# A change to a kernel

A Trainium2 kernel in raw Bass. Each change is traced through the code before it is run; then its result is given, and at the end why.

## The inputs

From the reference program:

~~~python
kernel_name = 'mk_xattn_ffn_d1_seqx_r8_4f8848'
~~~

The reference program's inputs, by name, type and shape:

~~~text
x: float32 [4, 256, 256]
ctx_1024: float32 [4, 256, 128]
L0_xattn_in_proj_w: float32 [256, 128]
L0_xattn_conv_w: float32 [256, 4]
L0_xattn_conv_b: float32 [256]
L0_xattn_x_proj_w: float32 [40, 256]
L0_xattn_dt_proj_w: float32 [256, 8]
L0_xattn_dt_proj_b: float32 [256]
L0_xattn_A_log: float32 [256, 16]
L0_xattn_D: float32 [256]
L0_ffn_sw1: float32 [2, 256, 176]
L0_ffn_sb1: float32 [2, 176]
L0_ffn_sw2: float32 [2, 176, 256]
L0_ffn_sb2: float32 [2, 256]
L0_ffn_rw1: float32 [32, 256, 176]
L0_ffn_rb1: float32 [32, 176]
L0_ffn_rw2: float32 [32, 176, 256]
L0_ffn_rb2: float32 [32, 256]
L0_ffn_router_w: float32 [256, 32]
L0_ffn_router_b: float32 [32]
~~~

## The kernel

This version passes the check below. Lines that stand in the diff are not repeated here, as marked.

~~~python
from contextlib import ExitStack
# ... lines 2 to 7 stand in the diff
AX = mybir.AxisListType
P = 128
B, L, DX = 4, 256, 256
DC_IN = 128
# ... lines 12 to 25 stand in the diff
                  ("alog", KD * NS), ("dd", KD), ("rw", KD * NR), ("rb", NR), ("b1", NT), ("ident", P)):
# ... lines 27 to 37 stand in the diff
            return ctx.enter_context(nc.sbuf_tensor(name, shape, dt))
        def ps(name, shape, dt=F32):
# ... lines 40 to 53 stand in the diff
        xbc = pv("xbc").rearrange("p (k m) -> p k m", k=KD)
        xdt = pv("xdt").rearrange("p (k m) -> p k m", k=KD)
        cw = pv("cw").rearrange("p (k m) -> p k m", k=KD)
        rw = pv("rw").rearrange("p (k m) -> p k m", k=KD)
        dtw = small[0:DR, 0:DX]
        b2x = small[:, DX:2 * DX]
        identb = sb("identb", [P, P], BF16)
# ... lines 61 to 97 stand in the diff
        sink = sb("sink", [P, 1])
        rep = sb("rep", [P, 2, NR + 2])
        ex = sb("ex", [P, 2, NR])
        mask = sb("mask", [P, 2, NR])
        em = sb("em", [P, 2, NR])
        sm = sb("sm", [P, 2])
        rsm = sb("rsm", [P, 2])
# ... lines 105 to 115 stand in the diff
        bb = ps("bb", [P, 2, L])
        cc = ps("cc", [P, 2, L])
        misc = ps("misc", [P, 2, L])
# ... lines 119 to 133 stand in the diff
            def __init__(self, eng, s):
                self.eng, self.s, self.n, self.per, self.base = eng, s, 0, 0, 0
            def start(self, b):
                if self.per == 0 and self.n:
                    self.per = self.n
                assert self.per == 0 or self.n == self.per
                self.n, self.base = 0, b * self.per
            def did(self, ins):
                ins.then_inc(self.s, 1)
                self.n += 1
            def wait(self):
                self.eng.wait_ge(self.s, self.base + self.n)
            def then(self, ins):
                self.did(ins)
                self.wait()
        def run(eng, ffn_pair, ffn_end, step):
            for name, _ in STEPS:
# ... lines 151 to 205 stand in the diff
                    if c == 0:
# ... lines 207 to 222 stand in the diff
                    pe.wait_ge(S["x1_done"], b + 1)
                    for k in range(KD):
                        mm = pe.matmul(misc[:, 0, :], meanw[:], x1[:, b % 2, k, :], start=k == 0, stop=k == KD - 1)
                    mm.then_inc(S["mean_done"], 1)
                elif name == "var":
                    pe.wait_ge(S["sq_done"], b + 1)
                    for k in range(KD):
                        mm = pe.matmul(misc[:, 0, :], meanw[:], sq[:, k, :], start=k == 0, stop=k == KD - 1)
                    mm.then_inc(S["var_done"], 1)
                elif name == "logits":
                    pe.wait_ge(S["xs_done"], b + 1)
                    for t in range(2):
                        for k in range(KD):
                            mm = pe.matmul(misc[:, t, 0:NR], xs[:, k, t * P:(t + 1) * P], rw[:, k, :],
                                           start=k == 0, stop=k == KD - 1)
                    mm.then_inc(S["logits_done"], 1)
                elif name == "turn":
                    pe.wait_ge(S["g3_done"], b + 1)
                    for t in range(2):
                        pe.transpose(miscb[0:3 * NR, t * P:(t + 1) * P],
                                     g3[:, t].rearrange("p a b -> p (a b)"), identb[:])
                    for t in range(2):
                        mm = pe.transpose(misc[0:NR + NSH, 1, t * P:(t + 1) * P], g34[:, t, :], ident)
                    mm.then_inc(S["turned"], 1)
            def second_layer(b, p):
# ... lines 248 to 275 stand in the diff
            run(pe, pair, lambda b: second_layer(b, NP - 1), step)
        @block.scalar
        def _(act):
            me = Steps(act, act_step)
# ... lines 280 to 309 stand in the diff
                            act.wait_ge(S["scan_done"], (b * NC + c - 1) * KD + k + 1)
                        for j in range(2):
                            n = k * NS + 2 * c + j
# ... lines 313 to 328 stand in the diff
                        ins = act.activation(ex[:, t, :], lg[:, t, 0:NR], ACT.Exp, bias=nm[:, t:t + 1])
# ... lines 330 to 346 stand in the diff
            dve.memset(g34[:], 1.0 / NSH).then_inc(S["stored"], 16)
            dve.wait_ge(ld_par, 32)
            dve.tensor_copy(identb[:], ident).then_inc(const_done, 1)
            dve.wait_ge(aexp_done, 1)
            dve.tensor_scalar(aneg[:], aneg[:], -1.0, None, ALU.mult).then_inc(aneg_done, 1)
            def step(name, b):
                if name == "xin":
# ... lines 354 to 411 stand in the diff
                    me.did(dve.tensor_tensor(sz[:], zz[:], rec[:], ALU.mult))
                elif type(name) is tuple:
                    c = name[1]
# ... lines 415 to 420 stand in the diff
                                                du[:, k:k + 1, :].broadcast_to([P, 2, L]), ALU.mult)
                    ins.then_inc(S["bu_done"], 1)
                    dve.wait_ge(S["bu_done"], g + 1)
                    for k in range(KD):
                        dve.wait_ge(S["da_ready"], g * KD + k + 1)
                        for j in range(2):
                            one = slice(j * L, (j + 1) * L)
                            ins = dve.tensor_tensor_scan(bu[:, k, one], dA[:, k, one], bu[:, k, one], 0.0, ALU.mult,
                                                         ALU.add)
                        ins.then_inc(S["scan_done"], 1)
# ... lines 431 to 519 stand in the diff
    import concourse.bacc as bacc
    from concourse.bass_utils import run_bass_kernel_spmd
    def get(n):
        return np.asarray(inputs[n])
    def halves(a):
        return a.reshape((KD, P) + a.shape[1:]).swapaxes(0, 1)
    x = get("x")
    xa = {k: get("L0_xattn_" + k) for k in ("in_proj_w", "conv_w", "conv_b", "x_proj_w", "dt_proj_w", "dt_proj_b",
                                            "A_log", "D")}
# ... lines 529 to 546 stand in the diff
        par[:, PAR[name][0]:PAR[name][1]] = a.reshape(P, -1)
    put("win", xa["in_proj_w"].T)
    put("xbc", np.concatenate([xp[:, :, DR:]] * 3, axis=2))
    put("xdt", xp[:, :, :DR])
    put("cw", halves(xa["conv_w"]))
    put("cb", halves(xa["conv_b"]))
    put("dtb", halves(xa["dt_proj_b"]))
    put("alog", halves(xa["A_log"]))
    put("dd", halves(xa["D"]))
    put("rw", halves(ff["router_w"]))
    put("rb", np.broadcast_to(ff["router_b"], (P, NR)))
    put("b1", b1.reshape(NT, P).T)
    put("ident", np.eye(P, dtype=f32))
    small = np.zeros((NR + NSH, 2 * DX), f32)
    small[:DR, :DX] = xa["dt_proj_w"].T
    small[:NR, DX:] = ff["rb2"]
    small[NR:, DX:] = ff["sb2"]
# ... lines 564 to 582 stand in the diff
    r = run_bass_kernel_spmd(nc, [arrays], core_ids=[0])
    o = r.results[0]["out_0"]
    return np.ascontiguousarray(o.transpose(2, 3, 1, 0).reshape(B, L, DX))
~~~

## The check

Each version is built for the chip and then run in the instruction-level simulator with its race detector on. The run must end, and the outputs must be finite and agree with the reference within bounds. A version can fail by a data race, a semaphore race, a deadlock, NaN or inf, wrong values, a read of memory that it has not written, or a refusal by the build. The simulator fills memory that was never written with NaN and refuses most reads of bytes that still belong to an earlier tile. The race detector takes semaphore waits and drains, with what follows from them, as order. Queue order serves between TensorE's matmuls and transposes, except in the row-tile case below; on another engine it does not order a compute instruction's write after an earlier compute instruction's read, whatever the distance. It also counts as data races, when nothing orders them, two engines on one PSUM bank and 32-partition quadrant, reads included; two matmuls from different row tiles of one tiling mode into one bank and quadrant; and two Pool instructions in which different Q7 cores both read or both write the same 16 partitions, the cores being counted from each operand's start partition. A wait on an engine's compute instruction covers its earlier compute instructions. Most reads of SBUF or PSUM bytes last written under another tensor's name are refused, padding included.

## Change 1, to the kernel above

~~~diff
--- before.py
+++ after.py
@@ -2,6 +2,7 @@
 import concourse.bass as bass
 from concourse import mybir
 F32 = mybir.dt.float32
+F32R = mybir.dt.float32r
 BF16 = mybir.dt.bfloat16
 ALU = mybir.AluOpType
 ACT = mybir.ActivationFunctionType
@@ -12,14 +13,17 @@
 KD = DX // P
 NS, DR, KC = 16, 8, 4
 NR, NSH, HID, TOPK = 32, 2, 176, 6
+NT_S = -(-NSH * HID // P)
 NT_R = NR * HID // P
-NT = -(-(NR + NSH) * HID // P)
-NP = (NT + 1) // 2
+NT = NT_S + NT_R
+PAIRS = [[0, 1], [2]] + [[t, t + 1] for t in range(NT_S, NT, 2)]
+NP = len(PAIRS)
 NC = NS // 2
 EPS = 1e-5
 LOWEST = -3.0e38
 HUGE = 3.0e38
 WCH = 4
+NW = -(-NT // WCH)
 PAR = {}
 _at = 0
 for _name, _n in (("win", DX), ("xbc", KD * 3 * 2 * NS), ("xdt", KD * DR), ("cw", KD * KC), ("cb", KD), ("dtb", KD),
@@ -27,11 +31,12 @@
     PAR[_name] = (_at, _at + _n)
     _at += _n
 NPAR = _at
-STEPS = [("xin", 0), ("conv", 0), ("u", 1), ("xdbl", 2), ("split", 2), ("dt", 3), ("delta", 3), ("zgate", 4)]
-STEPS += [(("chunk", c), 4 + (c * 14) // 8) for c in range(NC)]
-STEPS += [("x1", 18), ("mean", 19), ("centre", 19), ("var", 20), ("norm", 20), ("logits", 21), ("gates", 21),
-          ("turn", 23)]
-def xattn_ffn_kernel(nc: bass.Bass, xT_d, xr_d, ctx_d, par_d, small_d, wall_d, selg_d, selbc_d, out_d):
+STEPS = [("xin", 0), ("conv", 0), ("u", 1), ("xdbl", 2), ("split", 2), ("dt", 3), ("stats", 3), ("delta", 4)]
+STEPS += [(("chunk", c), 5 + (c * 14) // 8) for c in range(NC)]
+STEPS.insert([n for n, _ in STEPS].index(("chunk", 3)), ("zgate", 9))
+STEPS += [("x1", 19), ("mean", 20), ("centre", 20), ("var", 21), ("norm", 21), ("logits", 22)]
+OWN_STEPS = [("gates", 0), ("turn", 1)]
+def xattn_ffn_kernel(nc: bass.Bass, xT_d, xr_d, ctx_d, par_d, small_d, w1_d, w2_d, selg_d, selbc_d, out_d):
     ctx = ExitStack()
     with ctx:
         def sb(name, shape, dt=F32):
@@ -40,14 +45,16 @@
             return ctx.enter_context(nc.psum_tensor(name, shape, dt))
         def sem(name):
             return ctx.enter_context(nc.semaphore(name))
-        xT = sb("xT", [P, KD, B, L])
-        xr = sb("xr", [P, KD, B, DX])
+        xT = sb("xT", [P, KD, L])
+        xr = sb("xr", [P, KD, DX])
         ctxT = sb("ctxT", [P, B, L])
         par = sb("par", [P, NPAR])
         small = sb("small", [NR + NSH, 2 * DX])
-        wall = sb("wall", [P, NT, 4 * P])
+        w1h = sb("w1h", [P, NT, KD * P], F32R)
+        w1l = sb("w1l", [P, NT, KD * P], F32R)
+        w2 = sb("w2", [P, NT, DX])
         selg = sb("selg", [3 * NR, NT_R, P], BF16)
-        selbc = sb("selbc", [3 * 2 * NS, 2 * NS, P], BF16)
+        selbc = sb("selbc", [3 * 2 * NS, 2 * NS], BF16)
         def pv(name):
             return par[:, PAR[name][0]:PAR[name][1]]
         win, cb, dtb, dd, rb, b1, ident = (pv(n) for n in ("win", "cb", "dtb", "dd", "rb", "b1", "ident"))
@@ -61,37 +68,30 @@
         meanw = sb("meanw", [P, P])
         aneg = sb("aneg", [P, KD * NS])
         epsc = sb("epsc", [P, 1])
-        st6 = sb("st6", [P, KD * B, 6])
-        mv = sb("mv", [P, KD, B, 2])
-        rs1 = sb("rs1", [P, KD, B, 1])
-        t1 = sb("t1", [P, KD, B, 1])
+        st6 = sb("st6", [P, KD, 6])
+        mv = sb("mv", [P, KD, 2])
+        rs1 = sb("rs1", [P, KD])
+        nb1 = sb("nb1", [P, KD])
         cv = sb("cv", [P, KD, L])
         e1 = sb("e1", [P, KD, L])
         rec = sb("rec", [P, KD, L])
         u = sb("u", [P, KD, L])
-        bcx = sb("bcx", [96, L])
-        bcr = sb("bcr", [96, L])
-        bcm = sb("bcm", [96, L], BF16)
         bcs = sb("bcs", [96, L], BF16)
-        dtl = sb("dtl", [DR, L])
-        v, sp = rec, e1
         delta = sb("delta", [P, KD, L])
         du = sb("du", [P, KD, L])
-        zz = cv
         sz = sb("sz", [P, KD, L])
         dA = sb("dA", [P, KD, 2 * L])
         bu = sb("bu", [P, KD, 2 * L])
         pr = sb("pr", [P, KD, 2 * L])
         ya = sb("ya", [P, KD, 2 * L])
-        y = sb("y", [P, KD, L])
         x1 = sb("x1", [P, 2, KD, L])
-        xc = sb("xc", [P, KD, L])
-        sq = y
-        r2 = sb("r2", [P, L])
-        n1 = sb("n1", [P, L])
-        n2 = sb("n2", [P, L])
-        xs = sb("xs", [P, KD, L])
-        xn = sb("xn", [P, 2, KD, L])
+        bcr, bcm, dtl = e1[0:96, 0, :], e1[0:96, 1, 0:L // 2].bitcast(BF16), rec[0:DR, 0, :]
+        v, sp, zz = rec, e1, cv
+        y = pr[:, :, 0:L]
+        xc, sq, xs = e1, y, delta
+        r2, n1, n2 = cv[:, 0, :], cv[:, 1, :], rec[:, 0, :]
+        xh = sb("xh", [P, 2, KD, L], F32R)
+        xl = sb("xl", [P, 2, KD, L], F32R)
         lg = sb("lg", [P, 2, NR + 2])
         m8 = sb("m8", [P, 2, 8])
         nm = sb("nm", [P, 2])
@@ -105,11 +105,11 @@
         g34 = sb("g34", [P, 2, NR + NSH])
         gr = sb("gr", [P, 2, NR])
         g3 = sb("g3", [P, 2, 3, NR], BF16)
-        gst = sb("gst", [3 * NR, 2, L], BF16)
+        gst = sb("gst", [3 * NR, L], BF16)
         gT = sb("gT", [NR + NSH, L])
-        r = sb("r", [P, 2, 2, L])
-        hg = sb("hg", [P, 2, 2, L])
-        ot = sb("ot", [P, KD, L])
+        stage = sb("stage", [P, 2, WCH * KD * P])
+        r = stage[:, 0, :].rearrange("p (a b l) -> p a b l", a=2, b=2)
+        hg = stage[:, 1, :].rearrange("p (a b l) -> p a b l", a=2, b=2)
         z = [ps(f"z{i}", [P, 2, L]) for i in range(2)]
         gb = [ps(f"gb{i}", [P, 2, L]) for i in range(2)]
         acc = ps("acc", [P, KD, L])
@@ -119,15 +119,17 @@
         miscb = misc[:].rearrange("p a b -> p (a b)").bitcast(BF16)
         ld_ctx, ld_par, ld_xr, ld_xT, ld_sel, ld_selg = (sem(n) for n in
                                                          ("ld_ctx", "ld_par", "ld_xr", "ld_xT", "ld_sel", "ld_selg"))
-        ld_w = [sem(f"ld_w{i}") for i in range(-(-NT // WCH))]
-        dve_step, act_step, pool_step = sem("dve_step"), sem("act_step"), sem("pool_step")
+        ld_w1 = [sem(f"ld_w1_{i}") for i in range(2)]
+        ld_w2 = [sem(f"ld_w2_{i}") for i in range(NW)]
+        w1h_done, w1l_done = sem("w1h_done"), sem("w1l_done")
+        dve_step, dve_router_step, act_step = sem("dve_step"), sem("dve_router_step"), sem("act_step")
         aexp_done, aneg_done, const_done = sem("aexp_done"), sem("aneg_done"), sem("const_done")
-        var1_done, ln1_done, rstd1_done = sem("var1_done"), sem("ln1_done"), sem("rstd1_done")
-        names = ["xin_done", "conv_done", "econv_done", "u_done", "xdbl_done", "dtl_done", "bcs_done", "dt_done",
+        names = ["xin_done", "conv_done", "econv_done", "u_done", "dtlo_done", "xdbl_done", "dtl_done", "bcs_done", "dt_done",
                  "v_done", "sp_done", "delta_done", "zz_done", "ez_done", "b_ready", "c_ready", "bu_done", "da_ready",
                  "scan_done", "prod_done", "y_folded", "x1_done", "xs_done", "mean_done", "xc_done", "sq_done", "var_done", "r2_done",
-                 "xn_done", "logits_done", "nm_done", "ex_done", "g3_done", "turned", "gates_done",
-                 "z_ready", "relu_done", "hg_done", "acc_done", "ot_done", "stored", "bn_done"]
+                 "xh_done", "xl_done", "logits_done", "nm_done", "ex_done", "g3_done", "turned", "gates_done",
+                 "z_ready", "relu_done", "hg_done", "acc_done", "ot_done", "stored", "aggr_done", "rs1_done", "nb1_done",
+                 "cv0_done", "bc0_done", "y_added"]
         S = {n: sem(n) for n in names}
         block = ctx.enter_context(nc.Block())
         class Steps:
@@ -151,55 +153,82 @@
                 step(name, 0)
             with eng.Fori(0, B - 1) as i:
                 for p in range(NP):
-                    if ffn_pair:
-                        ffn_pair(i, p)
+                    ffn_pair(i, p)
+                    for name, at in OWN_STEPS:
+                        if at == p:
+                            step(name, i)
                     for name, at in STEPS:
                         if at == p:
                             step(name, i + 1)
-                if ffn_end:
-                    ffn_end(i)
-            if ffn_pair:
-                for p in range(NP):
-                    ffn_pair(B - 1, p)
-            if ffn_end:
-                ffn_end(B - 1)
+                ffn_end(i)
+            for p in range(NP):
+                ffn_pair(B - 1, p)
+                for name, at in OWN_STEPS:
+                    if at == p:
+                        step(name, B - 1)
+            ffn_end(B - 1)
+        def nothing(*_):
+            pass
+        def first(name, b):
+            return type(b) is int and b == 0
         @block.sync
         def _(eng):
             eng.dma_start(par[:], par_d).then_inc(ld_par, 16)
             eng.dma_start(ctxT[:], ctx_d).then_inc(ld_ctx, 16)
             eng.dma_start(small[:], small_d).then_inc(ld_par, 16)
-            eng.dma_start(xr[:], xr_d).then_inc(ld_xr, 16)
+            eng.dma_start(xr[:], xr_d[:, :, 0, :]).then_inc(ld_xr, 16)
             eng.dma_start(selbc[:], selbc_d).then_inc(ld_sel, 16)
-            eng.dma_start(xT[:], xT_d).then_inc(ld_xT, 16)
-            eng.dma_start(selg[:], selg_d).then_inc(ld_selg, 16)
-            for i, s in enumerate(ld_w):
+            eng.dma_start(xT[:], xT_d[:, :, 0, :]).then_inc(ld_xT, 16)
+            for i in range(NW):
                 a, e = i * WCH, min(NT, (i + 1) * WCH)
-                eng.dma_start(wall[:, a:e, :], wall_d[:, a:e, :]).then_inc(s, 16)
-            with eng.Fori(0, B) as i:
-                eng.wait_ge(S["ot_done"], i + 2)
-                eng.dma_start(out_d[:, :, i, :], ot[:]).then_inc(S["stored"], 16)
+                if i >= 2:
+                    eng.wait_ge(w1l_done, i - 1)
+                eng.dma_start(stage[:, i % 2, 0:(e - a) * KD * P].rearrange("p (t m) -> p t m", m=KD * P),
+                              w1_d[:, a:e, :]).then_inc(ld_w1[i % 2], 16)
+                eng.dma_start(w2[:, a:e, :], w2_d[:, a:e, :]).then_inc(ld_w2[i], 16)
+                if i == 1:
+                    eng.dma_start(selg[:], selg_d).then_inc(ld_selg, 16)
+            def store(b):
+                eng.wait_ge(S["ot_done"], b + 2)
+                eng.dma_start(out_d[:, :, b, :], x1[:, b % 2]).then_inc(S["stored"], 16)
+            with eng.Fori(0, B - 1) as i:
+                eng.wait_ge(S["zz_done"], i + 1)
+                eng.dma_start(xr[:], xr_d[:, :, i + 1, :]).then_inc(ld_xr, 16)
+                eng.wait_ge(S["x1_done"], i + 1)
+                eng.dma_start(xT[:], xT_d[:, :, i + 1, :]).then_inc(ld_xT, 16)
+                store(i)
+            store(B - 1)
             eng.wait_ge(S["stored"], 16 * (B + 1))
         @block.tensor
         def _(pe):
+            def sum_states(c):
+                for k in range(KD):
+                    for j in range(2):
+                        if k + j == 0:
+                            pe.wait_ge(S["prod_done"], c + 1)
+                        mm = pe.matmul(acc[:, k, :], ident, pr[:, k, j * L:(j + 1) * L], start=c + k + j == 0,
+                                       stop=c == NC - 1 and j == 1, skip_group_check=True)
+                mm.then_inc(S["y_added"], 1)
             def step(name, b):
                 if name == "xin":
                     if type(b) is int:
                         pe.wait_ge(ld_par, 32)
                         pe.wait_ge(ld_ctx, 16)
                     for k in range(KD):
-                        mm = pe.matmul(misc[:, k, :], win[:, k * P:(k + 1) * P], ctxT[:, b, :], start=True, stop=True)
+                        mm = pe.matmul(bb[:, k, :], win[:, k * P:(k + 1) * P], ctxT[:, b, :], start=True, stop=True)
                     mm.then_inc(S["xin_done"], 1)
                 elif name == "xdbl":
                     pe.wait_ge(S["u_done"], b + 1)
                     for k in range(KD):
-                        pe.matmul(misc[0:96, 0, :], xbc[:, k, :], u[:, k, :], start=k == 0, stop=k == KD - 1)
-                    for k in range(KD):
-                        mm = pe.matmul(misc[0:DR, 1, :], xdt[:, k, :], u[:, k, :], start=k == 0, stop=k == KD - 1)
+                        mm = pe.matmul(cc[0:DR, 0, :], xdt[:, k, :], u[:, k, :], start=k == 0, stop=k == KD - 1)
+                    mm.then_inc(S["dtlo_done"], 1)
+                    for k in range(KD):
+                        mm = pe.matmul(misc[0:96, 0, :], xbc[:, k, :], u[:, k, :], start=k == 0, stop=k == KD - 1)
                     mm.then_inc(S["xdbl_done"], 1)
                 elif name == "dt":
                     pe.wait_ge(S["dtl_done"], b + 1)
                     for k in range(KD):
-                        mm = pe.matmul(misc[:, k, :], dtw[:, k * P:(k + 1) * P], dtl[:], start=True, stop=True)
+                        mm = pe.matmul(bb[:, k, :], dtw[:, k * P:(k + 1) * P], dtl, start=True, stop=True)
                     mm.then_inc(S["dt_done"], 1)
                 elif type(name) is tuple:
                     c = name[1]
@@ -207,16 +236,25 @@
                         if type(b) is int:
                             pe.wait_ge(ld_sel, 16)
                         pe.wait_ge(S["bcs_done"], b + 1)
+                        pe.wait_ge(S["sp_done"], b + 1)
                     else:
                         pe.wait_ge(S["bu_done"], b * NC + c)
                     for j in range(2):
-                        mm = pe.matmul(bb[:, j, :], selbc[:, 2 * c + j, :], bcs[:], start=True, stop=True)
+                        mm = pe.matmul(bb[:, j, :], selbc[:, 2 * c + j:2 * c + j + 1].broadcast_to([96, P]), bcs[:],
+                                       start=True, stop=True)
                     mm.then_inc(S["b_ready"], 1)
                     if c:
                         pe.wait_ge(S["prod_done"], b * NC + c)
                     for j in range(2):
-                        mm = pe.matmul(cc[:, j, :], selbc[:, NS + 2 * c + j, :], bcs[:], start=True, stop=True)
+                        n = NS + 2 * c + j
+                        mm = pe.matmul(cc[:, j, :], selbc[:, n:n + 1].broadcast_to([96, P]), bcs[:],
+                                       start=True, stop=True)
                     mm.then_inc(S["c_ready"], 1)
+                    if first(name, b):
+                        if c:
+                            sum_states(c - 1)
+                        if c == NC - 1:
+                            sum_states(c)
                 elif name == "mean":
                     if type(b) is int:
                         pe.wait_ge(const_done, 3)
@@ -248,28 +286,34 @@
                 pe.wait_ge(S["hg_done"], b * NP + p + 1)
                 if p == 0:
                     pe.wait_ge(S["ot_done"], b + 1)
-                    for k in range(KD):
-                        pe.matmul(acc[:, k, :], b2x[:, k * P:(k + 1) * P], gT[:], start=k == 0, stop=False,
-                                  skip_group_check=True)
-                for t in range(2 * p, min(2 * p + 2, NT)):
-                    for k in range(KD):
-                        mm = pe.matmul(acc[:, k, :], wall[:, t, (2 + k) * P:(3 + k) * P], hg[:, p % 2, t % 2, :],
-                                       start=False, stop=t == NT - 1, skip_group_check=True)
+                for i, t in enumerate(PAIRS[p]):
+                    if t % WCH == 0:
+                        pe.wait_ge(ld_w2[t // WCH], 16)
+                    for k in range(KD):
+                        mm = pe.matmul(acc[:, k, :], w2[:, t, k * P:(k + 1) * P], hg[:, p % 2, i, :],
+                                       start=t + k == 0, stop=False, skip_group_check=True)
                 if p == NP - 1:
+                    for k in range(KD):
+                        mm = pe.matmul(acc[:, k, :], b2x[:, k * P:(k + 1) * P], gT[:], start=False, stop=True,
+                                       skip_group_check=True)
                     mm.then_inc(S["acc_done"], 1)
             def pair(b, p):
                 if p == 0:
+                    pe.wait_ge(S["xl_done"], b + 1)
+                if p == 2:
+                    pe.wait_ge(ld_selg, 16)
                     pe.wait_ge(S["gates_done"], b + 1)
-                    pe.wait_ge(S["xn_done"], b + 1)
-                    pe.wait_ge(ld_selg, 16)
-                for t in range(2 * p, min(2 * p + 2, NT)):
+                for i, t in enumerate(PAIRS[p]):
                     if t % WCH == 0:
-                        pe.wait_ge(ld_w[t // WCH], 16)
-                    for k in range(KD):
-                        mm = pe.matmul(z[p % 2][:, t % 2, :], wall[:, t, k * P:(k + 1) * P], xn[:, b % 2, k, :],
-                                       start=k == 0, stop=k == KD - 1)
-                    if t < NT_R:
-                        mm = pe.matmul(gb[p % 2][:, t % 2, :], selg[:, t, :], gst[:, b % 2, :], start=True, stop=True)
+                        pe.wait_ge(w1l_done, t // WCH + 1)
+                    for k in range(KD):
+                        one = slice(k * P, (k + 1) * P)
+                        xh_, xl_ = xh[:, b % 2, k, :], xl[:, b % 2, k, :]
+                        pe.matmul(z[p % 2][:, i, :], w1l[:, t, one], xh_, start=k == 0, stop=False)
+                        pe.matmul(z[p % 2][:, i, :], w1h[:, t, one], xl_, start=False, stop=False)
+                        mm = pe.matmul(z[p % 2][:, i, :], w1h[:, t, one], xh_, start=False, stop=k == KD - 1)
+                    if t >= NT_S:
+                        mm = pe.matmul(gb[p % 2][:, i, :], selg[:, t - NT_S, :], gst[:], start=True, stop=True)
                 mm.then_inc(S["z_ready"], 1)
                 if p:
                     second_layer(b, p - 1)
@@ -280,30 +324,57 @@
             act.preload_act_table_set("natural_log_exp_and_others")
             act.wait_ge(ld_par, 32)
             act.activation(aneg[:], pv("alog"), ACT.Exp).then_inc(aexp_done, 1)
+            todo = list(range(NW))
+            def split_w1(n):
+                for i in todo[:n]:
+                    a, e = i * WCH, min(NT, (i + 1) * WCH)
+                    act.wait_ge(ld_w1[i % 2], 16 * (i // 2 + 1))
+                    act.activation(w1h[:, a:e, :].rearrange("p t m -> p (t m)"), stage[:, i % 2, 0:(e - a) * KD * P],
+                                   ACT.Copy).then_inc(w1h_done, 1)
+                del todo[:n]
             def step(name, b):
                 if name == "xin":
                     me.start(b)
-                    if type(b) is int:
-                        act.wait_ge(var1_done, 1)
-                        act.activation(t1[:], mv[:, :, :, 1:2], ACT.Ln, bias=epsc[:]).then_inc(ln1_done, 1)
-                        act.wait_ge(ln1_done, 1)
-                        act.activation(rs1[:], t1[:], ACT.Exp, scale=-0.5).then_inc(rstd1_done, 1)
                 elif name == "conv":
+                    act.wait_ge(S["xin_done"], b + 1)
+                    for k in range(KD):
+                        ins = act.activation(cv[:, k, :], bb[:, k, :], ACT.Identity, scale=cw[:, k, KC - 1:KC],
+                                             bias=cb[:, k:k + 1])
+                    ins.then_inc(S["cv0_done"], 1)
                     act.wait_ge(S["conv_done"], b + 1)
                     act.activation(e1[:], cv[:], ACT.Exp, scale=-1.0).then_inc(S["econv_done"], 1)
+                elif name == "split":
+                    act.wait_ge(S["dtlo_done"], b + 1)
+                    act.activation(dtl, cc[0:DR, 0, :], ACT.Copy).then_inc(S["dtl_done"], 1)
+                    act.wait_ge(S["xdbl_done"], b + 1)
+                    act.activation(bcs[:], misc[0:96, 0, :], ACT.Copy).then_inc(S["bc0_done"], 1)
+                elif name == "stats":
+                    act.wait_ge(S["aggr_done"], b + 1)
+                    me.then(act.activation(rs1[:], mv[:, :, 1], ACT.Ln, bias=epsc[:]))
+                    act.activation(rs1[:], rs1[:], ACT.Exp, scale=-0.5).then_inc(S["rs1_done"], 1)
                 elif name == "delta":
-                    act.wait_ge(S["v_done"], b + 1)
-                    me.then(act.activation(sp[:], v[:], ACT.Abs))
-                    me.then(act.activation(sp[:], sp[:], ACT.Exp, scale=-1.0))
+                    act.wait_ge(S["dt_done"], b + 1)
+                    for k in range(KD):
+                        ins = act.activation(sp[:, k, :], bb[:, k, :], ACT.Abs, bias=dtb[:, k:k + 1])
+                    me.then(ins)
+                    me.did(act.activation(sp[:], sp[:], ACT.Exp, scale=-1.0))
+                    for k in range(KD):
+                        act.activation(v[:, k, :], bb[:, k, :], ACT.Relu, bias=dtb[:, k:k + 1])
+                    me.wait()
                     act.activation(sp[:], sp[:], ACT.Ln, bias=1.0).then_inc(S["sp_done"], 1)
                 elif name == "zgate":
+                    act.wait_ge(S["nb1_done"], b + 1)
+                    for k in range(KD):
+                        ins = act.activation(zz[:, k, :], xr[:, k, :], ACT.Identity, scale=rs1[:, k:k + 1],
+                                             bias=nb1[:, k:k + 1])
+                    ins.then_inc(S["zz_done"], 1)
                     act.wait_ge(S["zz_done"], b + 1)
                     act.activation(e1[:], zz[:], ACT.Exp, scale=-1.0).then_inc(S["ez_done"], 1)
                 elif type(name) is tuple:
                     c = name[1]
                     if c == 0:
                         act.wait_ge(S["delta_done"], b + 1)
-                        if type(b) is int:
+                        if first(name, b):
                             act.wait_ge(aneg_done, 1)
                     for k in range(KD):
                         if c:
@@ -313,16 +384,17 @@
                             ins = act.activation(dA[:, k, j * L:(j + 1) * L], delta[:, k, :], ACT.Exp,
                                                  scale=aneg[:, n:n + 1])
                         ins.then_inc(S["da_ready"], 1)
+                    if first(name, b):
+                        split_w1(2)
                 elif name == "centre":
                     act.wait_ge(S["xc_done"], b + 1)
-                    act.activation(sq[:], xc[:], ACT.Square).then_inc(S["sq_done"], 1)
+                    act.activation(sq, xc[:], ACT.Square).then_inc(S["sq_done"], 1)
                 elif name == "norm":
                     act.wait_ge(S["var_done"], b + 1)
-                    me.then(act.activation(r2[:], misc[:, 0, :], ACT.Ln, bias=epsc[:]))
-                    act.activation(r2[:], r2[:], ACT.Exp, scale=-0.5).then_inc(S["r2_done"], 1)
-                elif name == "logits":
+                    me.then(act.activation(r2, misc[:, 0, :], ACT.Ln, bias=epsc[:]))
+                    act.activation(r2, r2, ACT.Exp, scale=-0.5).then_inc(S["r2_done"], 1)
                     act.wait_ge(S["xs_done"], b + 1)
-                    act.activation(xn[:, b % 2], xs[:], ACT.Copy).then_inc(S["xn_done"], 1)
+                    act.activation(xh[:, b % 2], xs[:], ACT.Copy).then_inc(S["xh_done"], 1)
                 elif name == "gates":
                     act.wait_ge(S["nm_done"], b + 1)
                     for t in range(2):
@@ -330,17 +402,19 @@
                     ins.then_inc(S["ex_done"], 1)
                 elif name == "turn":
                     act.wait_ge(S["turned"], b + 1)
-                    act.activation(gst[:, b % 2, :], miscb[0:3 * NR, 0:L], ACT.Copy)
+                    act.activation(gst[:], miscb[0:3 * NR, 0:L], ACT.Copy)
                     act.activation(gT[:], misc[0:NR + NSH, 1, :], ACT.Copy).then_inc(S["gates_done"], 1)
             def pair(b, p):
+                if first("pair", b) or p == 0:
+                    act.wait_ge(w1l_done, NW)
                 act.wait_ge(S["z_ready"], b * NP + p + 1)
-                for t in range(2 * p, min(2 * p + 2, NT)):
-                    ins = act.activation(r[:, p % 2, t % 2, :], z[p % 2][:, t % 2, :], ACT.Relu, bias=b1[:, t:t + 1])
+                for i, t in enumerate(PAIRS[p]):
+                    ins = act.activation(r[:, p % 2, i, :], z[p % 2][:, i, :], ACT.Relu, bias=b1[:, t:t + 1])
                 ins.then_inc(S["relu_done"], 1)
-            run(act, pair, None, step)
+            run(act, pair, nothing, step)
         @block.vector
         def _(dve):
-            me = Steps(dve, dve_step)
+            me, own = Steps(dve, dve_step), Steps(dve, dve_router_step)
             dve.memset(epsc[:], EPS).then_inc(const_done, 1)
             dve.memset(meanw[:], 1.0 / DX).then_inc(const_done, 1)
             dve.memset(lg[:], LOWEST).then_inc(S["ot_done"], 1)
@@ -354,58 +428,46 @@
                     me.start(b)
                 elif name == "conv":
                     dve.wait_ge(S["xin_done"], b + 1)
-                    for k in range(KD):
-                        me.did(dve.tensor_scalar(cv[:, k, :], misc[:, k, :], cw[:, k, KC - 1:KC], cb[:, k:k + 1],
-                                                 ALU.mult, ALU.add))
+                    dve.wait_ge(S["cv0_done"], b + 1)
                     for s in range(1, KC):
-                        me.wait()
+                        if s > 1:
+                            me.wait()
                         for k in range(KD):
-                            ins = dve.scalar_tensor_tensor(cv[:, k, s:], misc[:, k, 0:L - s],
+                            ins = dve.scalar_tensor_tensor(cv[:, k, s:], bb[:, k, 0:L - s],
                                                            cw[:, k, KC - 1 - s:KC - s], cv[:, k, s:],
                                                            ALU.mult, ALU.add)
                             if s < KC - 1:
                                 me.did(ins)
                     ins.then_inc(S["conv_done"], 1)
-                    if type(b) is int:
-                        dve.wait_ge(ld_xr, 16)
-                        for n in range(KD * B):
-                            ins = dve.bn_stats(st6[:, n, :], xr[:, n // B, n % B, :])
-                        ins.then_inc(S["bn_done"], 1)
-                        dve.wait_ge(S["bn_done"], 1)
-                        for n in range(KD * B):
-                            ins = dve.bn_aggr(mv[:, n // B, n % B, :], st6[:, n, :])
-                        ins.then_inc(var1_done, 1)
                 elif name == "u":
                     dve.wait_ge(S["econv_done"], b + 1)
                     me.then(dve.tensor_scalar(e1[:], e1[:], 1.0, None, ALU.add))
                     me.then(dve.reciprocal(rec[:], e1[:]))
                     dve.tensor_tensor(u[:], cv[:], rec[:], ALU.mult).then_inc(S["u_done"], 1)
                 elif name == "split":
-                    dve.wait_ge(S["xdbl_done"], b + 1)
-                    me.did(dve.tensor_copy(bcx[:], misc[0:96, 0, :]))
-                    dve.tensor_copy(dtl[:], misc[0:DR, 1, :]).then_inc(S["dtl_done"], 1)
-                    me.wait()
-                    me.then(dve.tensor_copy(bcs[:], bcx[:]))
-                    me.then(dve.tensor_tensor(bcr[:], bcx[:], bcs[:], ALU.subtract))
-                    me.then(dve.tensor_copy(bcm[:], bcr[:]))
+                    dve.wait_ge(S["bc0_done"], b + 1)
+                    me.then(dve.tensor_tensor(bcr, misc[0:96, 0, :], bcs[:], ALU.subtract))
+                    me.then(dve.tensor_copy(bcm, bcr))
                     dve.tensor_copy(bcs[32:64, :], bcm[32:64, :])
                     dve.tensor_tensor(bcs[64:96, :], bcr[64:96, :], bcm[64:96, :],
                                       ALU.subtract).then_inc(S["bcs_done"], 1)
+                elif name == "stats":
+                    dve.wait_ge(ld_xr, b * 16 + 16)
+                    for k in range(KD):
+                        me.did(dve.bn_stats(st6[:, k, :], xr[:, k, :]))
+                    me.wait()
+                    dve.memset(sink[:], 0.0)
+                    for k in range(KD):
+                        ins = dve.bn_aggr(mv[:, k, :], st6[:, k, :])
+                    ins.then_inc(S["aggr_done"], 1)
+                    dve.wait_ge(S["rs1_done"], b + 1)
+                    dve.scalar_tensor_tensor(nb1[:], mv[:, :, 0], -1.0, rs1[:], ALU.mult,
+                                             ALU.mult).then_inc(S["nb1_done"], 1)
                 elif name == "delta":
-                    dve.wait_ge(S["dt_done"], b + 1)
-                    for k in range(KD):
-                        ins = dve.tensor_scalar(v[:, k, :], misc[:, k, :], dtb[:, k:k + 1], None, ALU.add)
-                    ins.then_inc(S["v_done"], 1)
                     dve.wait_ge(S["sp_done"], b + 1)
-                    me.then(dve.scalar_tensor_tensor(delta[:], v[:], 0.0, sp[:], ALU.max, ALU.add))
+                    me.then(dve.tensor_tensor(delta[:], v[:], sp[:], ALU.add))
                     dve.tensor_tensor(du[:], delta[:], u[:], ALU.mult).then_inc(S["delta_done"], 1)
                 elif name == "zgate":
-                    if type(b) is int:
-                        dve.wait_ge(rstd1_done, 1)
-                    for k in range(KD):
-                        ins = dve.tensor_scalar(zz[:, k, :], xr[:, k, b, :], mv[:, k, b, 0:1], rs1[:, k, b, :],
-                                                ALU.subtract, ALU.mult)
-                    ins.then_inc(S["zz_done"], 1)
                     dve.wait_ge(S["ez_done"], b + 1)
                     me.then(dve.tensor_scalar(e1[:], e1[:], 1.0, None, ALU.add))
                     me.then(dve.reciprocal(rec[:], e1[:]))
@@ -415,6 +477,8 @@
                     g = b * NC + c
                     if c:
                         dve.wait_ge(S["prod_done"], g)
+                    else:
+                        dve.wait_ge(S["delta_done"], b + 1)
                     dve.wait_ge(S["b_ready"], g + 1)
                     for k in range(KD):
                         ins = dve.tensor_tensor(bu[:, k, :].rearrange("p (j l) -> p j l", j=2), bb[:],
@@ -431,89 +495,107 @@
                     dve.wait_ge(S["c_ready"], g + 1)
                     for k in range(KD):
                         dve.wait_ge(S["scan_done"], g * KD + k + 1)
-                        if c > 1:
-                            dve.wait_ge(S["y_folded"], (b * NC + c - 2) * KD + k + 1 )
-                        dst = ya if c == 0 else pr
+                        if first(name, b):
+                            if c and k == 0:
+                                dve.wait_ge(S["y_added"], c)
+                        elif c > 1:
+                            dve.wait_ge(S["y_folded"], ((b - 1) * NC + c - 2) * KD + k + 1)
+                        dst = ya if c == 0 and not first(name, b) else pr
                         ins = dve.tensor_tensor(dst[:, k, :], bu[:, k, :], cc[:].rearrange("p a b -> p (a b)"), ALU.mult)
                     ins.then_inc(S["prod_done"], 1)
                 elif name == "x1":
-                    dve.wait_ge(S["y_folded"], (b + 1) * NC * KD)
-                    if type(b) is int:
-                        dve.wait_ge(ld_xT, 16)
-                    for k in range(KD):
-                        me.did(dve.scalar_tensor_tensor(y[:, k, :], u[:, k, :], dd[:, k:k + 1], y[:, k, :], ALU.mult,
+                    if first(name, b):
+                        dve.wait_ge(S["y_added"], NC)
+                    else:
+                        dve.wait_ge(S["y_folded"], b * NC * KD)
+                        dve.wait_ge(S["stored"], b * 16)
+                    dve.wait_ge(ld_xT, b * 16 + 16)
+                    ysum = acc if first(name, b) else y
+                    for k in range(KD):
+                        me.did(dve.scalar_tensor_tensor(y[:, k, :], u[:, k, :], dd[:, k:k + 1], ysum[:, k, :], ALU.mult,
                                                         ALU.add))
                     me.wait()
-                    me.then(dve.tensor_tensor(y[:], y[:], sz[:], ALU.mult))
-                    dve.tensor_tensor(x1[:, b % 2], y[:], xT[:, :, b, :], ALU.add).then_inc(S["x1_done"], 1)
+                    me.then(dve.tensor_tensor(y, y, sz[:], ALU.mult))
+                    dve.tensor_tensor(x1[:, b % 2], y, xT[:], ALU.add).then_inc(S["x1_done"], 1)
                 elif name == "centre":
                     dve.wait_ge(S["mean_done"], b + 1)
                     dve.tensor_tensor(xc[:], x1[:, b % 2], misc[:, 0:1, :].broadcast_to([P, KD, L]),
                                       ALU.subtract).then_inc(S["xc_done"], 1)
                 elif name == "norm":
                     dve.wait_ge(S["r2_done"], b + 1)
-                    me.then(dve.scalar_tensor_tensor(n1[:], misc[:, 0, :], EPS, r2[:], ALU.add, ALU.mult))
-                    me.then(dve.tensor_tensor(n2[:], n1[:], r2[:], ALU.mult))
-                    me.then(dve.tensor_scalar(n1[:], n2[:], -0.5, 1.5, ALU.mult, ALU.add))
-                    me.then(dve.tensor_tensor(n2[:], n1[:], r2[:], ALU.mult))
-                    dve.tensor_tensor(xs[:], xc[:], n2[:].rearrange("p (o l) -> p o l", o=1)
-                                      .broadcast_to([P, KD, L]), ALU.mult).then_inc(S["xs_done"], 1)
+                    me.then(dve.scalar_tensor_tensor(n1, misc[:, 0, :], EPS, r2, ALU.add, ALU.mult))
+                    me.then(dve.tensor_tensor(n2, n1, r2, ALU.mult))
+                    me.then(dve.tensor_scalar(n1, n2, -0.5, 1.5, ALU.mult, ALU.add))
+                    me.then(dve.tensor_tensor(n2, n1, r2, ALU.mult))
+                    dve.tensor_tensor(xs[:], xc[:], n2.rearrange("p (o l) -> p o l", o=1).broadcast_to([P, KD, L]),
+                                      ALU.mult).then_inc(S["xs_done"], 1)
+                    dve.wait_ge(S["xh_done"], b + 1)
+                    dve.tensor_tensor(xl[:, b % 2], xs[:], xh[:, b % 2].bitcast(F32), ALU.subtract).then_inc(S["xl_done"], 1)
                 elif name == "gates":
+                    own.start(b)
                     dve.wait_ge(S["logits_done"], b + 1)
-                    me.then(dve.tensor_tensor(lg[:, :, 0:NR], misc[:, :, 0:NR],
+                    own.then(dve.tensor_tensor(lg[:, :, 0:NR], misc[:, :, 0:NR],
                                               rb.rearrange("p (o n) -> p o n", o=1).broadcast_to([P, 2, NR]), ALU.add))
                     dve.memset(sink[:], 0.0)
                     for t in range(2):
-                        me.did(dve.max(m8[:, t, :], lg[:, t, 0:NR]))
-                    me.wait()
+                        own.did(dve.max(m8[:, t, :], lg[:, t, 0:NR]))
+                    own.wait()
                     dve.tensor_scalar(nm[:], m8[:, :, 0], -1.0, None, ALU.mult).then_inc(S["nm_done"], 1)
-                    me.then(dve.memset(m8[:, :, TOPK:8], LOWEST))
+                    own.then(dve.memset(m8[:, :, TOPK:8], LOWEST))
                     dve.memset(sink[:], 0.0)
                     for t in range(2):
-                        me.did(dve.match_replace(rep[:, t, :], m8[:, t, :], lg[:, t, :], HUGE))
-                    me.wait()
-                    me.then(dve.tensor_tensor(mask[:], rep[:, :, 0:NR], lg[:, :, 0:NR], ALU.not_equal))
+                        own.did(dve.match_replace(rep[:, t, :], m8[:, t, :], lg[:, t, :], HUGE))
+                    own.wait()
+                    own.then(dve.tensor_tensor(mask[:], rep[:, :, 0:NR], lg[:, :, 0:NR], ALU.not_equal))
                     dve.wait_ge(S["ex_done"], b + 1)
-                    me.then(dve.tensor_tensor(em[:], ex[:], mask[:], ALU.mult))
-                    me.then(dve.tensor_reduce(sm[:], em[:], AX.X, ALU.add))
-                    me.then(dve.reciprocal(rsm[:], sm[:]))
+                    own.then(dve.tensor_tensor(em[:], ex[:], mask[:], ALU.mult))
+                    own.then(dve.tensor_reduce(sm[:], em[:], AX.X, ALU.add))
+                    own.then(dve.reciprocal(rsm[:], sm[:]))
                     for t in range(2):
-                        me.did(dve.tensor_scalar(g34[:, t, 0:NR], em[:, t, :], rsm[:, t:t + 1], None, ALU.mult))
-                    me.wait()
-                    me.then(dve.tensor_copy(g3[:, :, 0, :], g34[:, :, 0:NR]))
-                    me.then(dve.tensor_tensor(gr[:], g34[:, :, 0:NR], g3[:, :, 0, :], ALU.subtract))
-                    me.then(dve.tensor_copy(g3[:, :, 1, :], gr[:]))
+                        own.did(dve.tensor_scalar(g34[:, t, 0:NR], em[:, t, :], rsm[:, t:t + 1], None, ALU.mult))
+                    own.wait()
+                    own.then(dve.tensor_copy(g3[:, :, 0, :], g34[:, :, 0:NR]))
+                    own.then(dve.tensor_tensor(gr[:], g34[:, :, 0:NR], g3[:, :, 0, :], ALU.subtract))
+                    own.then(dve.tensor_copy(g3[:, :, 1, :], gr[:]))
                     dve.tensor_tensor(g3[:, :, 2, :], gr[:], g3[:, :, 1, :], ALU.subtract).then_inc(S["g3_done"], 1)
             def pair(b, p):
                 dve.wait_ge(S["relu_done"], b * NP + p + 1)
-                if 2 * p < NT_R:
+                n = len(PAIRS[p])
+                if PAIRS[p][0] >= NT_S:
                     ins = dve.tensor_tensor(hg[:, p % 2], r[:, p % 2], gb[p % 2][:], ALU.mult)
                 else:
-                    n = min(2, NT - 2 * p)
                     ins = dve.tensor_scalar(hg[:, p % 2, 0:n], r[:, p % 2, 0:n], 1.0 / NSH, None, ALU.mult)
                 ins.then_inc(S["hg_done"], 1)
             def end(b):
                 dve.wait_ge(S["acc_done"], b + 1)
-                dve.wait_ge(S["stored"], b * 16 + 16)
-                dve.tensor_tensor(ot[:], acc[:], x1[:, b % 2], ALU.add).then_inc(S["ot_done"], 1)
+                dve.tensor_tensor(x1[:, b % 2], acc[:], x1[:, b % 2], ALU.add).then_inc(S["ot_done"], 1)
             run(dve, pair, end, step)
         @block.gpsimd
         def _(pool):
+            for i in range(NW):
+                a, e = i * WCH, min(NT, (i + 1) * WCH)
+                pool.wait_ge(w1h_done, i + 1)
+                pool.tensor_tensor(w1l[:, a:e, :].rearrange("p t m -> p (t m)"), stage[:, i % 2, 0:(e - a) * KD * P],
+                                   w1h[:, a:e, :].rearrange("p t m -> p (t m)").bitcast(F32),
+                                   ALU.subtract).then_inc(w1l_done, 1)
             def step(name, b):
+                if first(name, b):
+                    return
                 if type(name) is tuple:
                     c = name[1]
                     if c == 0:
                         return
                     pool.wait_ge(S["prod_done"], b * NC + c + 1)
                     for k in range(KD):
-                        if c > 1 :
-                            pool.wait_ge(S["y_folded"], (b * NC + c - 2) * KD + k + 1)
+                        if c > 1:
+                            pool.wait_ge(S["y_folded"], ((b - 1) * NC + c - 2) * KD + k + 1)
                         pool.tensor_tensor(ya[:, k, :], ya[:, k, :], pr[:, k, :], ALU.add).then_inc(S["y_folded"], 1)
                 elif name == "x1":
                     for k in range(KD):
-                        pool.wait_ge(S["y_folded"], (b * NC + NC - 2) * KD + k + 1)
-                        pool.tensor_tensor(y[:, k, :], ya[:, k, 0:L], ya[:, k, L:2 * L], ALU.add).then_inc(S["y_folded"], 1)
-            run(pool, None, None, step)
+                        pool.wait_ge(S["y_folded"], ((b - 1) * NC + NC - 2) * KD + k + 1)
+                        pool.tensor_tensor(y[:, k, :], ya[:, k, 0:L], ya[:, k, L:2 * L],
+                                           ALU.add).then_inc(S["y_folded"], 1)
+            run(pool, nothing, nothing, step)
 def kernel(**inputs):
     import ml_dtypes
     import numpy as np
@@ -529,18 +611,18 @@
     ff = {k: get("L0_ffn_" + k) for k in ("sw1", "sb1", "sw2", "sb2", "rw1", "rb1", "rw2", "rb2", "router_w",
                                           "router_b")}
     f32 = x.dtype
-    nh = (NR + NSH) * HID
+    ns, off = NSH * HID, NT_S * P
     w1 = np.zeros((DX, NT * P), f32)
-    w1[:, :NR * HID] = ff["rw1"].transpose(1, 0, 2).reshape(DX, -1)
-    w1[:, NR * HID:nh] = ff["sw1"].transpose(1, 0, 2).reshape(DX, -1)
+    w1[:, :ns] = ff["sw1"].transpose(1, 0, 2).reshape(DX, -1)
+    w1[:, off:] = ff["rw1"].transpose(1, 0, 2).reshape(DX, -1)
     w2 = np.zeros((NT * P, DX), f32)
-    w2[:NR * HID] = ff["rw2"].reshape(-1, DX)
-    w2[NR * HID:nh] = ff["sw2"].reshape(-1, DX)
+    w2[:ns] = ff["sw2"].reshape(-1, DX)
+    w2[off:] = ff["rw2"].reshape(-1, DX)
     b1 = np.zeros((NT * P,), f32)
-    b1[:NR * HID] = ff["rb1"].reshape(-1)
-    b1[NR * HID:nh] = ff["sb1"].reshape(-1)
-    wall = np.concatenate([w1.reshape(KD, P, NT, P).transpose(1, 2, 0, 3).reshape(P, NT, KD * P),
-                           w2.reshape(NT, P, DX).transpose(1, 0, 2)], axis=2)
+    b1[:ns] = ff["sb1"].reshape(-1)
+    b1[off:] = ff["rb1"].reshape(-1)
+    w1 = w1.reshape(KD, P, NT, P).transpose(1, 2, 0, 3).reshape(P, NT, KD * P)
+    w2 = w2.reshape(NT, P, DX).transpose(1, 0, 2)
     xp = halves(xa["x_proj_w"].T)
     par = np.zeros((P, NPAR), f32)
     def put(name, a):
@@ -564,19 +646,19 @@
     expert = np.arange(NR * HID) // HID
     selg = np.tile((expert[None, :] == np.arange(NR)[:, None]), (3, 1)).astype(ml_dtypes.bfloat16)
     selbc = np.tile(np.eye(2 * NS), (3, 1)).astype(ml_dtypes.bfloat16)
-    selbc = np.repeat(selbc[:, :, None], P, axis=2)
     arrays = {
         "in_xT": halves(x.transpose(2, 0, 1)),
         "in_xr": halves(x.transpose(1, 0, 2)),
         "in_ctx": get("ctx_1024").transpose(2, 0, 1),
         "in_par": par,
         "in_small": small,
-        "in_wall": wall,
+        "in_w1": w1,
+        "in_w2": w2,
         "in_selg": selg.reshape(3 * NR, NT_R, P),
         "in_selbc": selbc,
     }
     arrays = {k: np.ascontiguousarray(a) for k, a in arrays.items()}
-    nc = bacc.Bacc("TRN2", target_bir_lowering=False, num_devices=1)
+    nc = bacc.Bacc("TRN2", target_bir_lowering=False, num_devices=1, dynamic_dma_scratch_size=1024)
     args = [nc.dram_tensor(k, a.shape, mybir.dt.from_np(a.dtype), kind="ExternalInput").ap() for k, a in arrays.items()]
     out = nc.dram_tensor("out_0", (P, KD, B, L), F32, kind="ExternalOutput").ap()
     xattn_ffn_kernel(nc, *args, out)
~~~

### Trace

1. Hunks in the diff's order.
 - Constants: F32R added; shared tiles come first. NT_S = 3, NT_R = 44, NT = 47, PAIRS has 2 + 22 = 24 entries, NP = 24, NW = 12.
 - STEPS reordered with `stats` added; `gates` and `turn` move to `OWN_STEPS`.
 - SBUF: `xT`, `xr` hold one batch; `wall` becomes `w1h`, `w1l`, `w2`; `selbc` is narrow; many buffers become aliases of `e1`, `rec`, `cv`, `pr`, `delta`; `r`, `hg` live in `stage`.
 - Semaphores: `ld_w1`, `ld_w2`, `w1h_done`, `w1l_done`, `dve_router_step` and others.
 - `run`: OWN_STEPS run inside the loop with `i`, then with `B - 1`.
 - Sync: streams w1 chunks, reloads `xr`/`xT`, stores from `x1`.
 - PE: xin and dt write `bb`, `cc` takes dt-low, `sum_states` adds into `acc`, F32R triple matmuls.
 - ACT: splits w1, does first conv tap, split copies, stats, zgate.
 - DVE: stats per batch, `own = Steps(dve, dve_router_step)` for gates, output into `x1`.
 - Pool: computes `w1l`, skips batch 0 folds.
 - Host: weight order; scratch of 1024.

2. Space. Bytes per partition: par 781*4 = 3124; xT, xr, small 6144; ctxT 4096; w1h, w1l, w2 3*48128 = 144384; selg 11264; selbc, identb, meanw, aneg 960; cv, e1, rec, u 8192; bcs 512; delta, du, sz 6144; dA, bu, pr, ya 16384; x1 4096; xh, xl 8192; router tiles 2224; gst, gT 1536; stage 8192; small columns about 176. The sum is 225620. Active SBUF is 229376, and a 1024 byte scratch leaves 228352 if that argument counts bytes per partition. It fits by about 2.7 KB. PSUM is z, gb (4), acc, bb, cc, misc: 8 banks.

3. Weight streaming. Sync chunk i >= 2 waits `w1l_done >= i - 1`, so chunk i-2 has been consumed by Pool, which itself waited `w1h_done`. Chunk 2 waits for 1, chunk 11 for 10. ACT waits `16 * (i // 2 + 1)` on `ld_w1[i % 2]`; chunk i+2's DMA is issued only after chunk i was read, so the two cannot mix counts. `split_w1(2)` over 8 chunks empties 12 entries by chunk 5. `r` and `hg` overlay `stage`: `act.wait_ge(w1l_done, NW)` stands before the first relu, and DVE's `hg` follows `relu_done`. Closed.

4. Reloads. `xr` for i+1 is issued after `zz_done >= i + 1`; ACT's zz follows `nb1_done`, after the bn_stats reads. `xT` follows `x1_done`. Could sync hang in `store(i)`? Batch i+1's `xr` and `xT` were both issued before `store(i)`, and x1(i+1) needs only `stored >= 16*(i+1)`, which is store i-1 plus the 16 of the g34 memset. No cycle. The same wait protects `x1[b % 2]` from being overwritten while its store reads it.

5. Batch 0 state sums. PE chunk c runs `sum_states(c - 1)` after `prod_done >= c`, raising `y_added` to c; DVE chunk c waits `y_added >= c` before rewriting `pr`. At c = 7 PE adds states 6 and 7, so x1's `y_added >= 8` is met. `start` is true only for c = k = j = 0, and the Trainium skill's PSUM page says a first matmul clears the bits of the whole bank, so k = 1 overwrites on its first write. The later second layer restarts with `t + k == 0` after PE waited `x1_done`. Closed.

6. Later folds. Pool adds 14 folds and 2 sums per batch, 16 in all, from batch 1; x1 waits `b * NC * KD` = 16b. The offsets `(b - 1) * NC` agree.

7. Aliases. `dtl` in `rec`: ACT waits `dtlo_done`, after `u_done`. `sp` in `e1` over `bcr`/`bcm`: ACT's stats step waits `aggr_done`, a DVE instruction later than the split. `v` over `dtl`: ACT waits `dt_done`. `zz` in `cv`: DVE's u step lies before `nb1_done`. `xs` in `delta`: PE's logits reads end before DVE's gates wait on `logits_done`. `sq` in `pr`: `r2_done` follows `var_done`. Next conv into `cv`: ACT has waited `xs_done`. All closed.

8. `misc`: turn writes it at p = 1, xdbl at p = 2. Does xdbl overtake ACT's reads? `pe.wait_ge(S["gates_done"], b + 1)` at p == 2 stands ahead of it. Closed. `bb` before chunk 0: the new `sp_done` wait covers ACT's Abs and Relu reads.

9. Step counters. `Steps.start`:
 `if self.per == 0 and self.n: self.per = self.n` and `self.n, self.base = 0, b * self.per`.
 For `me`, the prologue calls `start(0)`, base 0, and leaves n equal to the steps of a batch; the loop's `start(i + 1)` then sets `per` and base (i+1)*per. Correct.

10. For `own`, is there any earlier call? `own.start(b)` stands only in `gates`, which is no longer in STEPS, so the prologue does not reach it. The first call is in the Fori body with `b = i`. There `per` = 0 and `n` = 0, so `per` stays 0 and `base = i * 0`, zero. The body is traced once with a register `i`, so every trip has these same waits.

11. By hand. Let N be the number of `own.did` calls in one gates. Trip i = 0: the semaphore starts at 0, the waits 1, 3, 4, ... are right, and it ends at N. Trip i = 1: the semaphore is at N already. `own.then(dve.tensor_tensor(lg[:, :, 0:NR], ...))` waits `>= 0 + 1`, met at once, though this trip's write would only raise it to N + 1. Then `dve.memset(sink[:], 0.0)` and `dve.max(m8[:, t, :], lg[:, t, 0:NR])` reads `lg`. Trip 2 is the same with 2N. The call with `B - 1` finds n = N, so `per` = N and base 3N, correct there.

12. Does something else order the write of `lg` before `max` in trip 1? Between them are only the stale wait and the memset, which carries no semaphore. `logits_done` precedes the write. The Trainium skill's Vector engine page says the pipeline drain does not make a same-engine read after a write safe, and that a semaphore is needed. One intervening op removed the stale values in its measurement, but the check's detector takes waits and drains as order, and neither is present. Further pairs have not even a memset: `em` write then `tensor_reduce` read, `sm` then `reciprocal`, `rsm` then the scalar operand of `tensor_scalar`, `g34` then `tensor_copy`. All of these waits are stale in trip 1.

13. Could this be a semaphore race instead? Only DVE increments `dve_router_step`, in queue order, and the value is already above the waited one; the wait is satisfied too early rather than by competing increments. The unordered access is to SBUF bytes.

14. The F32R operands remain: ACT and DVE write `xh`, `xl` and Pool writes `w1l` under those names, and PE reads them after `xl_done` and `w1l_done`. The Trainium skill does not say whether the builder demands more of them.

15. Forecast: the streaming, reloads, sums and aliases close. The router counter does not: its base is fixed at zero for loop trips 1 and 2, certain on every schedule with B = 4. The first meeting is `lg` written and read by DVE in gates of batch 1 with no live wait, which should be reported as a data race.

Verdict before the run: it fails with a data race (chance of passing: 4 in 100).

### Result

The version failed with a data race.

~~~text
RaceCondition: Single-core race (core 0)
READ(lg) without proper synchronization with prior op WRITE(lg) which is DVE instruction #250, but this READ is only synchronized with DVE instructions through #247.
Prior Instruction I-2094 : DVE TensorTensor wait:S[logits_done]>=R[DVE_tmp_2091] out=[dt.float32@lg_set:[[68, 128], [34, 2], [1, 32]]] in=[dt.float32@misc_set:[[512, 128], [256, 2], [1, 32]], dt.float32@par_set+574:[[781, 128], [0, 2], [1, 32]]] op=AluOpType.add  update:S[dve_router_step]++1
Current Instruction I-2097 : DVE Max out=[dt.float32@m8_set:[[16, 128], [1, 8]]] in=[dt.float32@lg_set:[[68, 128], [1, 32]]]  update:S[dve_router_step]++1
~~~

## Trying a fix

Steps 10 to 12 found it: the TensorTensor writing `lg` (DVE #250) and the Max reading it meet in trip 1, where `own.base` is zero, so synchronization stops at #247. A repair can give `own` its count, 15 `did` calls per `gates`, before the loop's first `start`.

~~~diff
--- before.py
+++ after.py
@@ -416,4 +416,5 @@
         def _(dve):
             me, own = Steps(dve, dve_step), Steps(dve, dve_router_step)
+            own.per = own.n = 15
             dve.memset(epsc[:], EPS).then_inc(const_done, 1)
             dve.memset(meanw[:], 1.0 / DX).then_inc(const_done, 1)
~~~

The first `own.start(i)` now passes its assert and sets `base = i * 15`, so each loop trip waits for its own increments. The count is 1, 2, 1, 2, 1, 3, 2 and 3, in all 15; the `start(B - 1)` assert checks it again. No tile or semaphore is added, only register arithmetic like that of `me`. A fault later than trip 1's gates, or wrong values, could still have been hidden, but the other traced orders close. Chance of passing: 88 in 100.

The patched version passed the check.

The run confirms that a base of `15 * i` gives every loop trip live waits and that no second fault shows in this check; the patched version was not run on a chip. It cures the fault: the added line only supplies the period, and the split of `OWN_STEPS` stays. It gives up nothing of the change. Both `me` counters start in the prologue, so no other place needs mending.

## Why change 1 failed

The deciding rule is the code's arithmetic in `Steps.start`, plus the check's rule that only waits and drains order a read after a write on DVE. A chip would likely be harmed (not run): the Vector engine page measured a statistic read stale as the next op's scalar operand, the place of `rsm` here. Before change 1 `gates` counted on `me`, whose period the prologue had set.

The trace in hindsight. Steps 10 and 11 decided it and hold: the first `own.start` lies in the loop, so later trips' waits are stale. Step 12 named the very pair of the message. Step 11's N is 15 when recounted, and step 2's sum of 225620 bytes adds up. Step 2 rested on what the scratch argument counts, and step 14 left the F32R operands open; the patched version, built with those lines unchanged, settles both for the build. The trace named no second fault, and the run showed none.

To carry over. When steps no longer run in the prologue, check that any counter which learns its per-trip period from an earlier call still has that call before the loop body is traced, or is given the period by hand as here.
